# A change to a kernel

A Trainium2 kernel in Tile. Each change is traced through the code before it is run; then its result is given, and at the end why.

## The inputs

From the reference program:

~~~python
kernel_name = 'mk_conv_attn_hybrid_d2_conv_nchw128_9bfef1'
~~~

The reference program's inputs, by name, type and shape:

~~~text
x: float32 [4, 128, 64, 64]
L0_conv_seed_tok_w: float32 [8, 128]
L0_conv_seed_tok_b: float32 [8]
L0_conv_seed_detok_w: float32 [128, 8]
L0_conv_seed_detok_b: float32 [128]
L0_conv_sm_in_w: float32 [66, 8]
L0_conv_sm_in_b: float32 [66]
L0_conv_sm_conv_w: float32 [48, 3]
L0_conv_sm_conv_b: float32 [48]
L0_conv_sm_A_log: float32 [2]
L0_conv_sm_D: float32 [2]
L0_conv_sm_dt_bias: float32 [2]
L0_conv_sm_rms_w: float32 [16]
L0_conv_sm_out_w: float32 [8, 16]
L0_conv_cm_in_w: float32 [2, 196, 16]
L0_conv_cm_in_b: float32 [2, 196]
L0_conv_cm_conv_w: float32 [2, 160, 3]
L0_conv_cm_conv_b: float32 [2, 160]
L0_conv_cm_A_log: float32 [2, 4]
L0_conv_cm_D: float32 [2, 4]
L0_conv_cm_dt_bias: float32 [2, 4]
L0_conv_cm_rms_w: float32 [2, 32]
L0_conv_cm_out_w: float32 [2, 16, 32]
L0_conv_cross_W: float32 [8, 8]
L0_conv_norm1_w: float32 [128]
L0_conv_norm1_b: float32 [128]
L0_conv_norm2_w: float32 [128]
L0_conv_norm2_b: float32 [128]
L0_conv_fc1_w: float32 [256, 128]
L0_conv_fc1_b: float32 [256]
L0_conv_dw_w: float32 [256, 1, 3, 3]
L0_conv_dw_b: float32 [256]
L0_conv_fc2_w: float32 [128, 256]
L0_conv_fc2_b: float32 [128]
L0_conv_skip_scale: float32 [1]
L1_attn_Wq: float32 [128, 128]
L1_attn_bq: float32 [128]
L1_attn_Wk: float32 [128, 128]
L1_attn_bk: float32 [128]
L1_attn_Wv: float32 [128, 128]
L1_attn_bv: float32 [128]
L1_attn_gamma: float32 [128]
L1_attn_beta: float32 [128]
L1_attn_Wo: float32 [128, 128]
L1_attn_bo: float32 [128]
L1_ffn_router_w: float32 [128, 8]
L1_ffn_router_b: float32 [8]
L1_ffn_expert_w: float32 [8, 128, 128]
L1_ffn_expert_b: float32 [8, 128]
~~~

## The kernel

This version passes the check below. Parts that the changes do not touch are left out, as marked.

~~~python
from contextlib import ExitStack
from itertools import islice
import numpy as np
import concourse.bass as bass
import concourse.tile as tile
from concourse import mybir
from concourse.masks import make_identity
F32 = mybir.dt.float32
F32R = mybir.dt.float32r
U32 = mybir.dt.uint32
AF = mybir.ActivationFunctionType
ALU = mybir.AluOpType
AX = mybir.AxisListType
ENG = mybir.EngineType
PSUM = bass.MemoryType.PSUM
NBATCH, C, IMG = 4, 128, 64
L = IMG * IMG
LB = 512
NBLK = L // LB
Q = 64
NT = LB // Q
NU = NT // 2
# ... lines 23 to 28 left out
        self.nh, self.n, self.nl = nh, n, nl
        self.row0, self.rows = row0, rows
        self.ng = nl // 4
        self.np = nl // 2
        self.di = nh * 8
        self.iB, self.iC, self.ix, self.iz, self.idt = 0, 384, 768, 1344, 1536
# ... lines 35 to 39 left out
def pack_mamba(s, in_w, in_b, conv_w, conv_b, A_log, D, dt_bias, rms_w, out_w):
    di, n = s.di, s.n
    W = np.zeros((4, 2, 16, s.nw), np.float32)
# ... lines 43 to 45 left out
    inT = in_w.T
    r = slice(0, s.rows)
    def col(at, n):
        return slice(at, at + n)
    for q in range(2):
        for k in range(3):
            for at, o in ((s.iB, di), (s.iC, di + n)):
                to = col(at + 128 * k + 64 * q, n)
                W[:, q, r, to] = inT[:, di + o:di + o + n]
                taps[:, to] = conv_w[o:o + n, k]
            to = col(s.ix + 192 * k + 64 + 32 * q, di)
            W[:, q, r, to] = inT[:, di:2 * di]
            taps[:, to] = conv_w[:di, k]
# ... lines 59 to 66 stand in the diff
    out = out.reshape(128, -1)
    W = W.reshape(128, -1)
    def put(name, stride, v):
# ... lines 70 to 83 left out
def cat(parts):
    at, where, arrays = 0, {}, []
    for name, a in parts:
        a = np.asarray(a, np.float32).reshape(a.shape[0], -1)
        if a.shape[0] < 128:
            a = np.concatenate([a, np.zeros((128 - a.shape[0], a.shape[1]), np.float32)])
        where[name] = (at, at + a.shape[1])
        arrays.append(a)
        at += a.shape[1]
# ... lines 93 to 102 stand in the diff
    pm = one[:, None, None] & (lane[:, None, None] // 2 == np.arange(4)[:, None]) & (
        head[:, None, None] == np.arange(4)[None, None])
    parts = [
        ("avg", np.full((128, 128), 1.0 / 128)),
        ("ms", (part[:, None] // 32 == part[None] // 32) / 32.0),
        ("mix", (part[:, None] % 16 == np.arange(16)[None])),
        ("two", (part % 32 < 2)[:, None]),
        ("iota", np.tile(np.arange(NEXP), (128, 1))),
        ("reset", np.tile(np.arange(LB) % Q != 0, (128, 1))),
# ... lines 112 to 128 stand in the diff
    def lk(name):
        return np.asarray(a["L0_conv_" + name])
    def at(name):
# ... lines 132 to 134 left out
    const, wc = constants()
# ... lines 136 to 140 left out
    tok = np.zeros((128, 32), np.float32)
# ... lines 142 to 167 left out
class Cols:
    def __init__(self, t, where):
        self.t, self.where = t, where
    def __call__(self, name, rows=None):
        lo, hi = self.where[name]
        return self.t[:, lo:hi] if rows is None else self.t[rows, lo:hi]
class Shared:
    def __init__(self, nc, const, ident, eps, fix):
        self.nc, self.const, self.ident, self.eps = nc, const, ident, eps
        self.xp = []
        for i in range(4):
# ... lines 179 to 184 stand in the diff
def run(*gens):
    live = [[g, 0, n] for g, n in gens]
    while live:
        e = min(live, key=lambda e: (e[1] + 1) / e[2])
# ... lines 189 to 197 left out
class Mamba:
    def __init__(self, sh, spec, name, w, cols, fix):
        self.sh, self.s, self.name = sh, spec, name
# ... lines 201 to 205 left out
        self.W = sh.wp.tile([128, 2048], F32R, tag="W", name="W_" + name)
        lo = slice(64, 128)
        for at in range(0, s.nw, LB):
# ... lines 209 to 221 left out
        self.bias = {}
# ... lines 223 to 232 left out
    def col(self, name):
        i = MCOLS.index(name)
        return self.cols[:, i:i + 1]
    def reset(self):
        nc, s = self.sh.nc, self.s
        self.first = True
        nc.gpsimd.memset(self.halo, 0.0)
        self.last = self.sh.work.tile([128, s.np * 32], F32, tag="last_" + self.name, name="last0_" + self.name)
        nc.gpsimd.memset(self.last, 0.0)
    def silu(self, out, d, kind, first):
        nc, bs = self.sh.nc, self.bias[kind]
        nc.scalar.activation(out, d, AF.Silu, bias=bs[:, 2:3])
# ... lines 245 to 251 stand in the diff
        ng, npr = s.ng, s.np
        it["turn"] = sh.turn
        sh.turn += 1
        it["first"], self.first = self.first, False
# ... lines 256 to 258 left out
        for k in range(4):
            src = hl[k % 2]
            if s.row0 == 16:
                pieces = [(32 * k, 32, src.rearrange("(p r) l -> r p l", r=32))]
            else:
                q4 = src.rearrange("(p q r) l -> q r p l", q=2, r=32)
# ... lines 265 to 272 stand in the diff
                             start=p == 0, stop=p == npr - 1)
        u = work.tile([128, LB], F32, tag="u", bufs=1, name="u")
        nc.scalar.activation(u, pd, AF.Abs, bias=self.bdt)
        rl = work.tile([128, LB], F32, tag="rl", bufs=1, name="rl")
# ... lines 277 to 309 stand in the diff
                         start=True, stop=True)
# ... lines 311 to 316 stand in the diff
        it["sdT"] = []
        for U in range(NU // 2):
            sdT = work.tile([128, ng, 8, 8], F32, tag="sdT", bufs=4, name="sdT")
            nc.vector.tensor_copy(sdT.rearrange("s g a r -> s a g r"),
                                  pt[:, 2 * U:2 * U + 2, :].rearrange("s u (j r) -> s (u j) r", r=32)[
# ... lines 322 to 328 stand in the diff
        ng, npr, first = s.ng, s.np, it["first"]
        n = 4 * npr
        x4, W = it["x4"], self.w
# ... lines 332 to 334 left out
        xs = big.tile([128, NU, ng, 2 * Q], F32, tag="xs", bufs=1, name="xs")
# ... lines 336 to 357 left out
        for kind, iw, out in (("B", s.iB, Bc), ("C", s.iC, Cc)):
            for i in range(npr // 2):
                d = sh.wide("ps_" + kind)
                for r in range(2):
                    for k in range(3):
                        nc.tensor.matmul(paired(d[:, r, :]), lhsT=W(iw + 128 * k),
                                         rhs=rhs(2 * i + r, k), start=k == 0, stop=k == 2)
                self.silu(out[:, 2 * i:2 * i + 2, :], d, kind, first)
        nc.scalar.preload_act_table_set(LNEXP)
# ... lines 367 to 373 stand in the diff
        for c in range(2):
            nc.scalar.copy(cd[:, c, 0:n], it["cds"][:, 0:n, None, NU * c:NU * c + NU].to_broadcast([128, n, 8, NU]))
        yield
        Bt = Bc.rearrange("p a (t l) -> p a t l", l=Q)
        Ct = Cc.rearrange("p a (t l) -> p a t l", l=Q)
# ... lines 379 to 381 left out
        for U in range(NU // 2):
            sdr = it["sdT"][U]
            bt = sh.wide("pt_b").rearrange("s b (a n) -> s b a n", n=128)[:, :, 0:npr, :]
            for i in range(2):
                for p in range(npr):
                    nc.tensor.transpose(bt[:, i, p, :], pair(Bc[:, p], 2 * U + i), sh.ident)
# ... lines 388 to 393 stand in the diff
                    nc.tensor.transpose(pt[:, g, i, :], xs[:, 2 * U + i, g, :], sh.ident)
            xT = pt.rearrange("s g u (j x) -> s (g u j) x", j=4)
# ... lines 396 to 400 left out
            xds.append(xd)
            xp = sh.xp[2 * (it["turn"] % 2) + U]
            xpf = xp.rearrange("s g a x -> s (g a) x")
            for f in range(2):
                nc.vector.tensor_mul(xpf[:, 0:m, 32 * f:32 * f + 16].rearrange("s a (h d) -> s a h d", d=8),
# ... lines 406 to 412 stand in the diff
                    for g in range(ng):
                        for c in range(2):
                            t = 2 * (2 * U + i) + c
                            for q in range(2):
                                rows = slice(64 * q, 64 * q + 64)
# ... lines 418 to 424 stand in the diff
            gms.append(gm)
            yield
        it["gm"], it["xp"] = gms, xps
        m = 32 * npr
        S = sh.wide("ps_st").rearrange("p c (x u) -> p c x u", u=NU)[:, :, 0:m, :]
# ... lines 430 to 441 left out
        for c in range(2):
            before = prev.rearrange("p (a d) -> p a d", d=8) if c == 0 else (
                st[:, 0, :, NU - 1].rearrange("p (a d) -> p a d", d=8))
            if c == 1 or not first:
                inj = work.tile([128, 16, 8], F32, tag="inj", bufs=1, name="inj")
                (nc.vector if c else nc.gpsimd).tensor_mul(
                    inj[:, 0:n, :], before, it["cds"][:, 0:n, NT + c:NT + c + 1].to_broadcast([128, n, 8]))
                nc.vector.tensor_add(S[:, c, :, 0], S[:, c, :, 0], inj[:, 0:n, :].rearrange("p a d -> p (a d)"))
            nc.vector.tensor_tensor_scan(
                st[:, c].rearrange("p x u -> p (x u)"), cd[:, c, 0:n].rearrange("p a d u -> p (a d u)"),
                S[:, c].rearrange("p x u -> p (x u)"), 0.0, ALU.mult, ALU.add)
# ... lines 453 to 458 stand in the diff
            for c in range(2):
                for lane in range(s.nl):
                    g, j, p, q = lane // 4, lane % 4, lane // 2, lane % 2
                    rows, t = slice(64 * q, 64 * q + 64), NU * c + u
                    state = prev[rows, 32 * p:32 * p + 32] if t == 0 else (
                        st[rows, (t - 1) // NU, 32 * p:32 * p + 32, (t - 1) % NU])
                    nc.tensor.matmul(dv[32 * j:32 * j + 32, u, g, c, :], lhsT=state, rhs=Ct[rows, p, 2 * u + c, :],
                                     start=True, stop=True)
        y = y.rearrange("p u g x -> p (u g x)")
        nc.vector.tensor_mul(y, d, y)
# ... lines 469 to 518 stand in the diff
                            j = 2 * k + jj
                            for c in range(2):
                                rows = slice(64 * c, 64 * c + 64)
                                nc.tensor.matmul(pyv[32 * j:32 * j + 32, c, :, Q * g:Q * g + Q],
                                                 lhsT=it["xp"][U][rows, g, 4 * i + j, 16 * f:16 * f + 32],
                                                 rhs=e[rows, jj, 2 * f:2 * f + 2, Q * g:Q * g + Q],
                                                 start=f == 0, stop=f == 1)
            for f, name in enumerate(("even", "odd")):
                for c in range(2):
                    nc.vector.scalar_tensor_tensor(y4[:, u, :, c, :], pyv[:, c, f, :].rearrange("p (g l) -> p g l", g=ng),
# ... lines 529 to 552 stand in the diff
        for g in range(ng):
            nc.tensor.matmul(po.rearrange("p (c u l) -> p c u l", c=2, l=Q), lhsT=self.wo[:, g, :], rhs=yg[:, g],
                             start=g == 0, stop=g == ng - 1)
        out(po)
        yield
def rsqrt(nc, out, in_, eps):
    nc.scalar.activation(out, in_, AF.Ln, bias=eps)
    nc.scalar.activation(out, out, AF.Exp, scale=-0.5)
def layer_norm(nc, pool, ps, avg, out, x, eps, tag):
    pm = ps("ps_mean")
    nc.tensor.matmul(pm, lhsT=avg, rhs=x, start=True, stop=True)
    nc.vector.tensor_sub(out, x, pm)
    r = pool.tile([128, LB], F32, tag=tag, name="ln_r")
    nc.scalar.activation(r, out, AF.Square)
    pv = ps("ps_var")
    nc.tensor.matmul(pv, lhsT=avg, rhs=r, start=True, stop=True)
    r = pool.tile([128, LB], F32, tag=tag, name="ln_r")
# ... lines 570 to 572 left out
def group_norm(nc, const, fix, tmp, ps, x, eps):
    mean = fix.tile([128, NBATCH], F32, name="gn_mean")
    var = fix.tile([128, NBATCH], F32, name="gn_var")
    for b in range(NBATCH):
        xb = tmp.tile([128, L], F32, tag="gnx", name="gnx")
        (nc.sync if b % 2 == 0 else nc.scalar).dma_start(out=xb, in_=x[b])
        st = tmp.tile([128, NBLK, 6], F32, tag="bn", name="bn")
        for k in range(NBLK):
            nc.vector.bn_stats(st[:, k, :], xb[:, k * LB:(k + 1) * LB])
        mv = tmp.tile([128, 2], F32, tag="mv", name="mv")
        nc.vector.bn_aggr(mv, st)
        nc.vector.tensor_copy(mean[:, b:b + 1], mv[:, 0:1])
        nc.vector.tensor_copy(var[:, b:b + 1], mv[:, 1:2])
    pm = ps("ps_gm")[:, 0:NBATCH]
    nc.tensor.matmul(pm, lhsT=const("grp"), rhs=mean, start=True, stop=True)
    shift = fix.tile([128, NBATCH], F32, name="gn_shift")
    nc.vector.tensor_copy(shift, pm)
    nc.vector.tensor_sub(mean, mean, shift)
    nc.vector.tensor_mul(mean, mean, mean)
    nc.vector.tensor_add(var, var, mean)
    pv = ps("ps_gv")[:, 0:NBATCH]
    nc.tensor.matmul(pv, lhsT=const("grp"), rhs=var, start=True, stop=True)
    scale = fix.tile([128, NBATCH], F32, name="gn_scale")
    rsqrt(nc, scale, pv, eps)
    nc.vector.scalar_tensor_tensor(shift, shift, -1.0, scale, ALU.mult, ALU.mult)
    return scale, shift
def blk(k):
    return slice(k * LB, (k + 1) * LB)
def layer0(tc, T, td, const, ident, eps, where, batches):
    nc = tc.nc
    with ExitStack() as ctx:
        fix = ctx.enter_context(tc.tile_pool(name="fix0", bufs=1))
        psw = ctx.enter_context(tc.tile_pool(name="psw", bufs=2, space=PSUM))
        dram = ctx.enter_context(tc.tile_pool(name="dram0", bufs=1, space=bass.MemoryType.DRAM))
        def ps(name):
            return psw.tile([128, LB], F32, tag="w", name=name)
        pbt = fix.tile(list(T["pb"].shape), F32, name="pb")
        nc.gpsimd.dma_start(out=pbt, in_=T["pb"])
# ... lines 611 to 620 stand in the diff
        wmix = fix.tile([128, 8, 16], F32, name="wmix")
        with tc.tile_pool(name="mixing", bufs=1) as tmp:
            ws = tmp.tile([128, 8], F32, name="ws")
            m = tmp.tile([128, 1], F32, name="ws_m")
# ... lines 625 to 633 left out
        work = ctx.enter_context(tc.tile_pool(name="work", bufs=2))
        big = ctx.enter_context(tc.tile_pool(name="big", bufs=2))
        sh.work, sh.big, sh.ps = work, big, ps
        sh.wp = ctx.enter_context(tc.tile_pool(name="wp", bufs=2))
        sh.psd = ctx.enter_context(tc.tile_pool(name="psd", bufs=2, space=PSUM))
        sh.psy = ctx.enter_context(tc.tile_pool(name="psy", bufs=1, space=PSUM))
        gfd = dram.tile([128, L], F32, name="gfd")
        def load(b, k):
# ... lines 642 to 655 stand in the diff
                nc.sync.dma_start(out=hl[i], in_=t.bitcast(F32))
            return hl
        mamba = {}
        def branch(name):
            if name not in mamba:
                mamba[name] = Mamba(sh, SEED if name == "seed" else CASC, name, T["w_" + name], T["c_" + name], fix)
# ... lines 662 to 685 stand in the diff
                nc.sync.dma_start(out=gfd[:, blk(self.k)], in_=gf)
            def front(self):
                return self.m.front(self.it)
            def before(self):
                return gfd[:, blk(self.k)]
            def back(self):
                if self.i != 0:
                    self.ys = work.tile([128, LB], F32, tag="ys", name="ys")
                    nc.sync.dma_start(out=self.ys, in_=self.before())
                return self.m.back(self.it, self.done)
# ... lines 696 to 740 stand in the diff
                                               accum_out=sums[b][:, k:k + 1])
                nc.sync.dma_start(out=td[b, :, blk(k)], in_=ys)
        def ffn(b):
            outs, accs = {}, {}
            gmix = work.tile([128, 1], F32, tag="gmix", name="gmix")
            tot = work.tile([128, 1], F32, tag="tot", name="tot")
            nc.vector.tensor_reduce(tot, sums.pop(b), AX.X, ALU.add)
            pg = ps("ps_mix")[:, 0:1]
# ... lines 749 to 776 stand in the diff
                w1 = P("fc1").rearrange("p (g o) -> p g o", g=2)
                accs[k] = []
                for g in range(2):
# ... lines 780 to 782 left out
                    if k == NBLK - 1:
                        nc.gpsimd.memset(h[:, 9, :], 0.0)
# ... lines 785 to 799 stand in the diff
                        tap = h[:, i // 3:i // 3 + 8, i % 3:i % 3 + IMG]
                        w = P("dw")[:, 9 * g + i:9 * g + i + 1]
                        if i == 0:
# ... lines 803 to 822 stand in the diff
                nc.sync.dma_start(out=td[b, :, blk(k)], in_=t)
                yield
            for k in range(NBLK + 2):
                if k < NBLK:
                    yield from merge(k)
                if k > 1:
# ... lines 829 to 836 stand in the diff
            if n < len(every):
                items.append(Cascade(every[n][0], 0, every[n][1]))
# ... lines 839 to 854 stand in the diff
                    run((pending, FFN))
                pending = ffn(items[s - 1].b)
        run((pending, FFN))
def layer1(tc, T, td, const, ident, eps, where, out, batches):
# ... lines 859 to 861 left out
    with ExitStack() as ctx:
        fix = ctx.enter_context(tc.tile_pool(name="fix1", bufs=1))
        kvp = ctx.enter_context(tc.tile_pool(name="kv", bufs=3))
        work = ctx.enter_context(tc.tile_pool(name="work1", bufs=2))
        dram = ctx.enter_context(tc.tile_pool(name="dram1", bufs=2, space=bass.MemoryType.DRAM))
# ... lines 867 to 869 left out
        def ps(name):
            return psm.tile([128, LB], F32, tag="m", name=name)
        pct = fix.tile(list(T["pc"].shape), F32, name="pc")
        nc.scalar.dma_start(out=pct, in_=T["pc"])
        P = Cols(pct, where["pc"])
# ... lines 875 to 879 left out
        nc.vector.tensor_copy(ones2, const("two").to_broadcast([128, 128]))
# ... lines 881 to 886 left out
        ctx.enter_context(tc.manual_schedule(engines={ENG.PE, ENG.DVE, ENG.Pool}))
        qscale = 1.0 / float(np.sqrt(np.float32(HD)))
        qds, kds, vds, cds = {}, {}, {}, {}
        def tmp(tag, name=None, bufs=2, dtype=F32):
# ... lines 891 to 899 left out
            pm = ps("ps_mean")
            nc.tensor.matmul(pm, lhsT=const("avg"), rhs=tk, start=True, stop=True)
# ... lines 902 to 906 left out
            pv = ps("ps_var")
            nc.tensor.matmul(pv, lhsT=const("avg"), rhs=r, start=True, stop=True)
# ... lines 909 to 978 left out
            nc.tensor.matmul(pm, lhsT=const("avg"), rhs=tk, start=True, stop=True)
# ... lines 980 to 985 left out
            nc.tensor.matmul(pv, lhsT=const("avg"), rhs=r, start=True, stop=True)
# ... lines 987 to 1062 left out
        def load(u):
            if u >= len(units):
                return
            b, h, k = units[u]
            if h == 0 and k == 0:
                while ahead or todo:
                    if not ahead:
                        ahead.append(start(todo.pop(0)))
                    advance(ahead)
            k4 = kvp.tile([128, L], F32R, tag="k4", name="k4")
            for j in range(4):
                nc.sync.dma_start(out=k4[32 * j:32 * j + 32, :].bitcast(F32),
                                  in_=kds[b][j // 2, HD * h:HD * h + HD, :])
            q4 = work.tile([128, LB], F32R, tag="q4", bufs=5, name="q4")
            for j in range(4):
                nc.sync.dma_start(out=q4[32 * j:32 * j + 32, :].bitcast(F32),
                                  in_=qds[b][j % 2, HD * h:HD * h + HD, blk(k)])
            V = kvp.tile([128, NQT, HD], F32, tag="V", name="V")
            nc.sync.dma_start(out=V.rearrange("p t d -> p (t d)"), in_=vds[b][h])
            k4s[u], q4s[u], Vs[u] = k4, q4, V
# ... lines 1083 to 1179 left out
        PREP = 10 * NBLK
        todo, live = [], []
# ... lines 1182 to 1191 left out
        pending, sums, budget = None, [], 0.0
# ... lines 1193 to 1229 left out
        for _, task in timed:
            next(task)
        behind += [start(task) for _, task in soon]
        while behind:
            advance(behind)
def emit(tc, T, where, out, batches=range(NBATCH), layers=(0, 1), td=None):
# ... lines 1236 to 1243 stand in the diff
        eps = cp.tile([128, 1], F32, name="eps")
        nc.gpsimd.memset(eps, 1e-5)
        if td is None:
            dram = ctx.enter_context(tc.tile_pool(name="dram", bufs=1, space=bass.MemoryType.DRAM))
            td = dram.tile([NBATCH, C, L], F32, name="td")
# ... lines 1249 to 1256 left out
    arrays, where = pack_inputs(inputs)
    T = {k: nc.dram_tensor(f"in_{k}", v.shape, F32, kind="ExternalInput").ap() for k, v in arrays.items()}
# ... lines 1259 to 1263 left out
~~~

## The check

Each version is built for the chip and then run in the instruction-level simulator with its race detector on. The run must end, and the outputs must be finite and agree with the reference within bounds. A version can fail by a data race, a semaphore race, a deadlock, NaN or inf, wrong values, a read of memory that it has not written, or a refusal by the build. The simulator fills memory that was never written with NaN and refuses most reads of bytes that still belong to an earlier tile. Tile gives a tile its slot at its first write; tiles of one tag take their slots in the order in which the code first writes them, while other ready work may be reordered; a deadlock over slots is found when the kernel is built. The race detector takes semaphore waits and drains, with what follows from them, as order. Queue order serves between TensorE's matmuls and transposes, except in the row-tile case below; on another engine it does not order a compute instruction's write after an earlier compute instruction's read, whatever the distance. It also counts as data races, when nothing orders them, two engines on one PSUM bank and 32-partition quadrant, reads included; two matmuls from different row tiles of one tiling mode into one bank and quadrant; and two Pool instructions in which different Q7 cores both read or both write the same 16 partitions, the cores being counted from each operand's start partition. A wait on an engine's compute instruction covers its earlier compute instructions. Most reads of SBUF or PSUM bytes last written under another tensor's name are refused, padding included.

## Change 1, to the kernel above

~~~diff
--- before.py
+++ after.py
@@ -59,8 +59,9 @@
         W[:, q, r, col(s.iz + 64 + 32 * q, di)] = inT[:, :di]
         for p in range(s.np):
             g, j = (2 * p + q) // 4, (2 * p + q) % 4
-            for role in range(2):
-                W[:, q, r, col(s.idt + 128 * p + 32 * j + 8 * g + 4 * role, s.nh)] = inT[:, 2 * di + 2 * n:]
+            for copy in range(4):
+                to = col(s.idt + 128 * p + 32 * j + 16 * (copy // 2) + 8 * g + 4 * (copy % 2), s.nh)
+                W[:, q, r, to] = inT[:, 2 * di + 2 * n:]
     for lane in range(s.nl):
         g, j = lane // 4, lane % 4
         out[32 * j:32 * j + di, g, s.row0 * lane:s.row0 * lane + s.rows] = out_w.T
@@ -93,10 +94,9 @@
     return np.ascontiguousarray(np.concatenate(arrays, 1)), where
 def constants():
     part = np.arange(128)
-    j, g, role, head = part // 32, part % 32 // 8, part % 8 // 4, part % 4
-    live = g < 2
-    one = live & (role == 0)
-    two = live & (role == 1)
+    j, half, g, role, head = part // 32, part % 32 // 16, part % 16 // 8, part % 8 // 4, part % 4
+    first, second = role == 0, role == 1
+    one = first & (half == 0)
     lane = 4 * g + j
     hp_head = (part % 32) // 8
     heads, groups = np.arange(4)[None], np.arange(2)[None]
@@ -112,17 +112,18 @@
         ("sel", one[:, None] & (lane[:, None] % 2 == part[None] // 64)),
         ("pm", (pm.reshape(128, 16, 1) & (np.arange(NT + 2) % NU != 0)[None, None] | (
             pm.reshape(128, 16, 1) & (np.arange(NT + 2) >= NT)[None, None]))),
-        ("rep0", one[:, None] & (g == 0)[:, None] & (j[:, None] == part[None] // 32) & (head[:, None] == hp_head[None])),
-        ("rep1", one[:, None] & (g == 1)[:, None] & (j[:, None] == part[None] // 32) & (head[:, None] == hp_head[None])),
-        ("ra", one[:, None] & (head[:, None] == heads)),
-        ("rb", two[:, None] & (head[:, None] == heads)),
-        ("la", -1.0 * (two[:, None] & (g[:, None] == groups))),
-        ("lb", one[:, None] & (g[:, None] == groups)),
-        ("s_side", two[:, None]),
+        ("ra", first[:, None] & (head[:, None] == heads)),
+        ("rb", second[:, None] & (head[:, None] == heads)),
+        ("la", -1.0 * (second[:, None] & (g[:, None] == groups))),
+        ("lb", first[:, None] & (g[:, None] == groups)),
+        ("low", -1.0 * (half == 1)[:, None]),
+        ("s_side", second[:, None]),
         ("even", (hp_head % 2 == 0)[:, None]),
         ("odd", (hp_head % 2 == 1)[:, None]),
         ("tri", np.arange(Q)[None] >= part[:, None] % Q),
         ("grp", (part[:, None] // 4 == part[None] // 4) / 4.0),
+        ("rep0", first[:, None] & (g == 0)[:, None] & (j[:, None] == part[None] // 32) & (head[:, None] == hp_head[None])),
+        ("rep1", first[:, None] & (g == 1)[:, None] & (j[:, None] == part[None] // 32) & (head[:, None] == hp_head[None])),
     ]
     return cat(parts)
 def pack_inputs(a):
@@ -179,6 +180,8 @@
             xp = fix.tile([128, 2, 8, 48], F32, name=f"xp{i}")
             nc.gpsimd.memset(xp, 0.0)
             self.xp.append(xp)
+        self.lt = fix.tile([128, 2, 2, 256], F32R, name="lt")
+        nc.gpsimd.memset(self.lt.bitcast(F32), 0.0)
         self.turn = 0
     def wide(self, name):
         return self.psd.tile([128, 2, LB], F32, tag="d", name=name)
@@ -245,7 +248,7 @@
         if first:
             for i in range(2):
                 nc.scalar.activation(out[:, :, i:i + 1], d[:, :, i:i + 1], AF.Silu, bias=bs[:, i:i + 1])
-    PREP = 7
+    PREP = 12
     def prep(self, it, hl):
         sh, s, nc = self.sh, self.s, self.sh.nc
         big, work, const = sh.big, sh.work, sh.const
@@ -265,8 +268,9 @@
                 pieces = [(32 * k + 16 * q, 16, q4[q, 0:16]) for q in range(2)]
             for to, n, piece in pieces:
                 nc.sync.dma_start(out=x4[to:to + n, :, 2:].bitcast(F32), in_=piece)
+        yield
+        yield
         nc.gpsimd.tensor_copy(self.halo, x4[:, :, LB:].bitcast(F32))
-        yield
         pd = sh.ps("ps_dt")
         for p in range(npr):
             nc.tensor.matmul(paired(pd), lhsT=self.w(s.idt + 128 * p), rhs=taps(x4, p, 2),
@@ -277,33 +281,40 @@
         nc.scalar.activation(rl, pd, AF.Relu, bias=self.bdt)
         yield
         nc.scalar.activation(u, u, AF.Exp, scale=-1.0)
+        yield
         w1 = work.tile([128, LB], F32, tag="w1", bufs=1, name="w1")
         nc.vector.tensor_scalar(w1, u, 1.0, None, ALU.add)
         yield
         sd = work.tile([128, LB], F32, tag="sd", bufs=1, name="sd")
         nc.scalar.activation(sd, w1, AF.Ln)
         nc.vector.scalar_tensor_tensor(w1, w1, 1.0, u, ALU.subtract, ALU.subtract)
-        nc.gpsimd.tensor_sub(rl, rl, w1)
+        nc.vector.tensor_sub(rl, rl, w1)
         yield
         nc.vector.tensor_add(sd, sd, rl)
         nc.vector.tensor_scalar(rl, sd, self.A, None, ALU.mult)
-        acs = work.tile([128, LB], F32, tag="acs", bufs=3, name="acs")
+        acs = work.tile([128, LB], F32, tag="acs", bufs=1, name="acs")
         nc.vector.tensor_tensor_scan(acs, const("reset"), rl, 0.0, ALU.mult, ALU.add)
-        it["acs"] = acs
         acs3 = acs.rearrange("p (c l) -> p c l", l=Q)
+        yield
+        hi = work.tile([128, LB], F32R, tag="w1", bufs=1, name="ah")
+        nc.scalar.copy(hi, acs)
         u3 = u.rearrange("p (c l) -> p c l", l=Q)
         nc.gpsimd.tensor_sub(u3, acs3[:, :, Q - 1:Q].to_broadcast([128, NT, Q]), acs3)
-        yield
-        nc.scalar.activation(u, u, AF.Exp, scale=const("s_side"))
-        nc.vector.tensor_mul(sd, sd, u)
         cde = work.tile([128, NT + 2], F32, tag="cde", name="cde")
         ends = acs.rearrange("p (u c l) -> p c u l", c=2, l=Q)[:, :, :, Q - 1]
         nc.scalar.activation(cde[:, 0:NT].rearrange("p (c u) -> p c u", c=2), ends, AF.Exp)
         nc.scalar.activation(cde[:, NT:], ends[:, :, 0], AF.Exp)
+        yield
+        a2 = work.tile([128, LB], F32R, tag="a2", bufs=3, name="a2")
+        nc.vector.scalar_tensor_tensor(a2, hi.bitcast(F32), const("low"), acs, ALU.mult, ALU.add)
+        it["a2"] = a2
+        nc.scalar.activation(u, u, AF.Exp, scale=const("s_side"))
         n = 4 * npr
         cdx = work.tile([128, 16, NT + 2], F32, tag="cdx", bufs=1, name="cdx")
         nc.gpsimd.tensor_mul(cdx[:, 0:n, :], cde[:, None, :].to_broadcast([128, n, NT + 2]),
                              const("pm").rearrange("p (a t) -> p a t", a=16)[:, 0:n, :])
+        yield
+        nc.vector.tensor_mul(sd, sd, u)
         yield
         pd = sh.ps("ps_cd")[:, 0:n * (NT + 2)]
         nc.tensor.matmul(pd, lhsT=const("sel"), rhs=cdx[:, 0:n, :].rearrange("p a b -> p (a b)"),
@@ -311,6 +322,7 @@
         cds = work.tile([128, 16, NT + 2], F32, tag="cds", name="cds")
         nc.vector.tensor_copy(cds[:, 0:n, :].rearrange("p a t -> p (a t)"), pd)
         it["cds"] = cds
+        yield
         pt = sh.ps("pt_sd").rearrange("s (u r) -> s u r", r=128)
         for u in range(NU):
             nc.tensor.transpose(pt[:, u, :], sd[:, 2 * u * Q:2 * (u + 1) * Q], sh.ident)
@@ -322,7 +334,7 @@
                                       :, :, 0:8 * ng].rearrange("s a (g r) -> s a g r", r=8))
             it["sdT"].append(sdT.rearrange("s g a r -> s (g a) r"))
         yield
-    FRONT = 8
+    FRONT = 10
     def front(self, it):
         sh, s, nc = self.sh, self.s, self.sh.nc
         big, work, const = sh.big, sh.work, sh.const
@@ -367,7 +379,7 @@
         yield
         d = sh.wide("ps_ea")
         for g in range(ng):
-            nc.tensor.matmul(d[:, g, :], lhsT=const(f"rep{g}"), rhs=it["acs"], start=True, stop=True)
+            nc.tensor.matmul(d[:, g, :], lhsT=sh.rep[g], rhs=it["a2"], start=True, stop=True)
         y = big.tile([128, NU, ng, 2 * Q], F32, tag="y", bufs=2, name="y")
         nc.scalar.activation(by_tile(y), d[:, 0:ng, :].rearrange("p g (u x) -> p g u x", u=NU), AF.Exp)
         cd = work.tile([128, 2, 16, 8, NU], F32, tag="cd", bufs=1, name="cd")
@@ -388,6 +400,7 @@
             bT = work.tile([128, 2, npr, 128], F32, tag="bT", name="bT")
             nc.scalar.copy(bT, bt)
             bTs.append(bT)
+            yield
             pt = sh.ps("pt_x").rearrange("s (g u x) -> s g u x", g=2, u=2)[:, 0:ng]
             for i in range(2):
                 for g in range(ng):
@@ -406,7 +419,6 @@
                                      xT[:, :, 16 * f:16 * f + 16].rearrange("s a (h d) -> s a h d", d=8),
                                      sdr[:, :, 2 * f:2 * f + 2, None].to_broadcast([128, m, 2, 8]))
             xps.append(xp)
-            yield
             d = sh.wide("ps_g")[:, :, 0:256 * ng].rearrange("s q (u h g l) -> s q u h g l", u=2, h=2, g=ng)
             for i in range(2):
                 for jj in range(2):
@@ -418,7 +430,7 @@
                                 nc.tensor.matmul(d[64 * c:64 * c + 64, q, i, jj, g, :],
                                                  lhsT=Bt[rows, 2 * g + jj, t, :], rhs=Ct[rows, 2 * g + jj, t, :],
                                                  start=True, stop=True)
-            gm = work.tile([128, 2, 2, 2, ng * Q], F32, tag="gm", bufs=4, name="gm")
+            gm = work.tile([128, 2, 2, 2, ng * Q], F32, tag="gm", bufs=3, name="gm")
             nc.vector.tensor_mul(gm.rearrange("s q u h (g l) -> s q (u h g) l", l=Q),
                                  d.rearrange("s q u h g l -> s q (u h g) l"),
                                  const("tri")[:, None, None, :].to_broadcast([128, 2, 4 * ng, Q]))
@@ -453,6 +465,8 @@
         self.last = work.tile([128, s.np * 32], F32, tag="last_" + self.name, name="last_" + self.name)
         nc.gpsimd.tensor_copy(self.last[:, :, None], st[:, 1, :, NU - 1:NU])
         yield
+        self.sides(it, 0)
+        yield
         d = sh.wide("ps_yo").rearrange("p b x -> p (b x)")[:, 0:NT * ng * Q]
         dv = d.rearrange("p (u g c l) -> p u g c l", u=NU, g=ng, c=2)
         for u in range(NU):
@@ -469,50 +483,55 @@
         nc.vector.scalar_tensor_tensor(y, xs.rearrange("p u g x -> p (u g x)"), self.col("D"), y, ALU.mult, ALU.add)
         it["y"], it["zs"] = y, zs.rearrange("p u g x -> p (u g x)")
         yield
-    BACK = 13
+    def sides(self, it, U):
+        sh, ng, nc = self.sh, self.s.ng, self.sh.nc
+        a3 = it["a2"].bitcast(F32).rearrange("p (u c l) -> p u c l", c=2, l=Q)[:, 2 * U:2 * U + 2]
+        rt = sh.work.tile([128, 4, 2, 2, Q], F32R, tag="rt", bufs=1, name="rt")
+        for h in range(4):
+            nc.scalar.activation(rt[:, h], a3, AF.Identity, bias=sh.const("rb")[:, h:h + 1],
+                                 scale=sh.const("ra")[:, h:h + 1])
+        for g in range(ng):
+            for i in range(2):
+                live = sh.lt[:, g, i].rearrange("p (c x) -> p c x", x=128)[:, :, 0:Q]
+                nc.scalar.activation(live, a3[:, i], AF.Identity, bias=sh.const("lb")[:, g:g + 1],
+                                     scale=sh.const("la")[:, g:g + 1])
+        it["rt"] = rt
+    BACK = 12
     def back(self, it, out):
         sh, s, nc = self.sh, self.s, self.sh.nc
         work, const, ng = sh.work, sh.const, s.ng
-        acs3 = it["acs"].rearrange("p (u c l) -> p u c l", c=2, l=Q)
         y, zs = it["y"], it["zs"]
         y4 = y.rearrange("p (u g c l) -> p u g c l", u=NU, g=ng, c=2)
-        es, rl = {}, {}
+        es = {}
         def exponentials(u):
-            U, i = divmod(u, 2)
-            if i == 0:
-                a3 = acs3[:, u:u + 2]
-                rt = work.tile([128, 4, 2, 2, Q], F32, tag="rt", bufs=1, name="rt")
-                for h in range(4):
-                    nc.vector.tensor_scalar(rt[:, h], a3, const("ra")[:, h:h + 1], const("rb")[:, h:h + 1],
-                                            ALU.mult, ALU.add)
-                lt = work.tile([128, ng, 2, 2, Q], F32, tag="lt", bufs=1, name="lt")
+            i = u % 2
+            rt = it["rt"]
+            ds = [sh.wide("ps_d") for _ in range(2)]
+            for j2 in range(2):
                 for g in range(ng):
-                    nc.vector.tensor_scalar(lt[:, g], a3, const("la")[:, g:g + 1], const("lb")[:, g:g + 1],
-                                            ALU.mult, ALU.add)
-                rl[U] = rt, lt
-            rt, lt = rl[U]
-            ds = [sh.wide("ps_d") for _ in range(2)]
-            for g in range(ng):
-                for j in range(4):
-                    rows = slice(32 * j, 32 * j + 32)
-                    dv = ds[j // 2][:, j % 2, 0:256 * ng].rearrange("s (h g l) -> s h g l", h=4, g=ng)
-                    for c in range(2):
-                        nc.tensor.matmul(dv[64 * c:64 * c + 64, :, g, :], lhsT=lt[rows, g, i, c, :],
-                                         rhs=rt[rows, :, i, c, :], start=True, stop=True)
+                    for j in (2 * j2, 2 * j2 + 1):
+                        rows = slice(32 * j, 32 * j + 32)
+                        dv = ds[j2][:, j % 2, 0:256 * ng].rearrange("s (h g l) -> s h g l", h=4, g=ng)
+                        for c in range(2):
+                            nc.tensor.matmul(dv[:, :, g, :], lhsT=sh.lt[rows, g, i, Q * c:Q * c + 128],
+                                             rhs=rt[rows, :, i, c, :], start=c == 0, stop=c == 1)
             es[u] = []
             for k in range(2):
                 e = work.tile([128, 2, 4, ng * Q], F32, tag="e", bufs=E_BUFS, name="e")
                 nc.scalar.activation(e.rearrange("s j h x -> s j (h x)"), ds[k][:, :, 0:256 * ng], AF.Exp)
                 es[u].append(e)
+        def weigh(u):
+            U, i = divmod(u, 2)
+            for k, e in enumerate(es[u]):
+                for jj in range(2):
+                    nc.vector.scalar_tensor_tensor(
+                        e[:, jj], e[:, jj], 1.0,
+                        it["gm"][U][:, jj, i, k:k + 1, :].to_broadcast([128, 4, ng * Q]), ALU.min, ALU.mult)
         def within(u):
             U, i = divmod(u, 2)
             py = sh.psy.tile([128, 2, LB], F32, tag="y", name="py")
             pyv = py[:, :, 0:128 * ng].rearrange("p c (h x) -> p c h x", h=2)
             for k, e in enumerate(es.pop(u)):
-                for jj in range(2):
-                    nc.vector.scalar_tensor_tensor(
-                        e[:, jj], e[:, jj], 1.0,
-                        it["gm"][U][:, jj, i, k:k + 1, :].to_broadcast([128, 4, ng * Q]), ALU.min, ALU.mult)
                 for g in range(ng):
                     for f in range(2):
                         for jj in range(2):
@@ -529,24 +548,31 @@
                                                    const(name), y4[:, u, :, c, :], ALU.mult, ALU.add)
         exponentials(0)
         yield
+        exponentials(1)
+        weigh(0)
+        self.sides(it, 1)
+        yield
         for u in range(NU):
+            within(u)
             if u + 1 < NU:
-                exponentials(u + 1)
-                yield
-            within(u)
+                weigh(u + 1)
+            if u + 2 < NU:
+                exponentials(u + 2)
             yield
         n = NT * ng * Q
         nc.gpsimd.tensor_mul(zs, y, zs)
         yield
         nc.scalar.activation(y, zs, AF.Square)
+        yield
         d = sh.wide("ps_ms").rearrange("p b x -> p (b x)")[:, 0:n]
         for i in range(ng):
             nc.tensor.matmul(d[:, i * LB:(i + 1) * LB], lhsT=const("ms"), rhs=y[:, i * LB:(i + 1) * LB],
                              start=True, stop=True)
-        yield
         nc.scalar.activation(y, d, AF.Ln, bias=sh.eps, scale=4.0 / s.nh)
         nc.scalar.activation(y, y, AF.Exp, scale=-0.5)
+        yield
         nc.vector.scalar_tensor_tensor(y, zs, self.col("rms"), y, ALU.mult, ALU.mult)
+        yield
         yield
         yg = y.rearrange("p (u g c l) -> p g c u l", u=NU, g=ng, c=2)
         po = sh.ps("ps_out")
@@ -611,10 +637,13 @@
         P = Cols(pbt, where["pb"])
         sh = Shared(nc, const, ident, eps, fix)
         with tc.tile_pool(name="gn", bufs=2) as tmp:
-            lo, hi = where["const"]["grp"]
-            grp = tmp.tile([128, 128], F32, name="grp")
-            nc.gpsimd.dma_start(out=grp, in_=T["const"][:, lo:hi])
-            scale, shift = group_norm(nc, lambda name: grp, fix, tmp, ps, T["x"], eps)
+            lo = where["const"]["grp"][0]
+            more = tmp.tile([128, 384], F32, name="more")
+            nc.gpsimd.dma_start(out=more, in_=T["const"][:, lo:lo + 384])
+            scale, shift = group_norm(nc, lambda name: more[:, 0:128], fix, tmp, ps, T["x"], eps)
+            rep = fix.tile([128, 256], F32R, name="rep")
+            nc.vector.tensor_copy(rep, more[:, 128:384])
+            sh.rep = [rep[:, 0:128], rep[:, 128:256]]
         h1 = [fix.tile([128, 10, 66], F32, name=f"h1_{i}") for i in range(2)]
         for t in h1:
             nc.gpsimd.memset(t, 0.0)
@@ -642,14 +671,14 @@
             xin = work.tile([128, LB], F32, tag="xg", bufs=3, name="xin")
             nc.sync.dma_start(out=xin, in_=T["x"][b, :, blk(k)])
             return xin
-        def normed(b, k):
-            xg = load(b, k)
-            nc.vector.tensor_scalar(xg, xg, scale[:, b:b + 1], shift[:, b:b + 1], ALU.mult, ALU.add)
-            return xg
-        def halves(x):
-            hl = dram.tile([2, 128, LB], F32, tag="hl", bufs=8, name="hl")
+        def normed(b, xg):
+            nc.scalar.activation(xg, xg, AF.Identity, bias=shift[:, b:b + 1], scale=scale[:, b:b + 1])
+        def high(x):
             hi = work.tile([128, LB], F32R, tag="hi", bufs=1, name="hi")
             nc.scalar.copy(hi, x)
+            return hi
+        def low(x, hi):
+            hl = dram.tile([2, 128, LB], F32, tag="hl", bufs=8, name="hl")
             lo = work.tile([128, LB], F32R, tag="lo", bufs=1, name="lo")
             nc.vector.tensor_sub(lo, x, hi.bitcast(F32))
             for i, t in enumerate((hi, lo)):
@@ -662,24 +691,28 @@
             return mamba[name]
         class Seed:
             def __init__(self, k):
-                self.k, self.i, self.last = k, None, False
-            def prep(self):
-                k, it = self.k, {}
-                self.it = it
-                self.m = branch("seed")
-                if k == 0:
-                    self.m.reset()
+                self.k, self.i, self.last, self.name = k, None, False, "seed"
+            def outer(self):
+                k = self.k
+                xs = [load(b, k) for b in range(2)]
+                yield
                 pg = ps("ps_tok")
                 for b in range(NBATCH):
-                    nc.tensor.matmul(pg[32 * b:32 * b + 32, :], lhsT=P("tok"), rhs=normed(b, k),
-                                     start=True, stop=True)
+                    normed(b, xs[b])
+                    nc.tensor.matmul(pg[32 * b:32 * b + 32, :], lhsT=P("tok"), rhs=xs[b], start=True, stop=True)
+                    if b < 2:
+                        xs.append(load(b + 2, k))
                 g = work.tile([128, LB], F32, tag="xg", bufs=3, name="g")
                 nc.vector.tensor_scalar(g, pg, P("tokb"), None, ALU.add)
                 nc.sync.dma_start(out=gfd[:, blk(k)], in_=g)
                 yield
-                hl = halves(g)
-                yield
-                yield from self.m.prep(it, hl)
+                self.hl = low(g, high(g))
+                yield
+            def prep(self):
+                self.m, self.it = branch(self.name), {}
+                if self.k == 0:
+                    self.m.reset()
+                return self.m.prep(self.it, self.hl)
             def done(self, po):
                 gf = self.ys
                 nc.vector.tensor_add(gf, po, gf)
@@ -696,45 +729,46 @@
         sums, mids = {}, {}
         class Cascade(Seed):
             def __init__(self, b, i, k):
-                self.b, self.i, self.k = b, i, k
+                self.b, self.i, self.k, self.name = b, i, k, f"casc{i}"
                 self.last = i == 1 and k == NBLK - 1
+            def outer(self):
+                b, k = self.b, self.k
+                if self.i == 1:
+                    return
+                xg = load(b, k)
+                yield
+                normed(b, xg)
+                yield
+                pm = ps("ps_mean")
+                nc.tensor.matmul(pm, lhsT=const("avg"), rhs=xg, start=True, stop=True)
+                nc.vector.tensor_sub(xg, xg, pm)
+                yield
+                r = work.tile([128, LB], F32, tag="sq", name="ln_r")
+                nc.scalar.activation(r, xg, AF.Square)
+                yield
+                pv = ps("ps_var")
+                nc.tensor.matmul(pv, lhsT=const("avg"), rhs=r, start=True, stop=True)
+                rsqrt(nc, r, pv, eps)
+                yield
+                nc.vector.tensor_mul(xg, xg, r)
+                nc.vector.tensor_scalar(xg, xg, P("n1w"), P("n1b"), ALU.mult, ALU.add)
+                nc.sync.dma_start(out=td[b, :, blk(k)], in_=xg)
+                yield
+                self.hl = low(xg, high(xg))
+                yield
             def prep(self):
                 b, i, k = self.b, self.i, self.k
-                self.it = {}
-                self.m = branch(f"casc{i}")
-                if k == 0:
-                    self.m.reset()
                 if i == 1:
+                    self.hl = mids.pop((b, k))
                     if k == 0:
                         sums[b] = work.tile([128, NBLK], F32, tag="sums", name="sums")
-                    hl = mids.pop((b, k))
-                    yield from self.m.prep(self.it, hl)
-                    return
-                xg = normed(b, k)
-                pm = ps("ps_mean")
-                nc.tensor.matmul(pm, lhsT=const("avg"), rhs=xg, start=True, stop=True)
-                xn = xg
-                nc.vector.tensor_sub(xn, xg, pm)
-                yield
-                r = work.tile([128, LB], F32, tag="sq", name="ln_r")
-                nc.scalar.activation(r, xn, AF.Square)
-                pv = ps("ps_var")
-                nc.tensor.matmul(pv, lhsT=const("avg"), rhs=r, start=True, stop=True)
-                yield
-                rsqrt(nc, r, pv, eps)
-                nc.vector.tensor_mul(xn, xn, r)
-                nc.vector.tensor_scalar(xn, xn, P("n1w"), P("n1b"), ALU.mult, ALU.add)
-                nc.sync.dma_start(out=td[b, :, blk(k)], in_=xn)
-                yield
-                hl = halves(xn)
-                yield
-                yield from self.m.prep(self.it, hl)
+                return super().prep()
             def before(self):
                 return td[self.b, :, blk(self.k)]
             def done(self, po):
                 b, k = self.b, self.k
                 if self.i == 0:
-                    mids[b, k] = halves(po)
+                    mids[b, k] = low(po, high(po))
                     return
                 ys = self.ys
                 nc.vector.scalar_tensor_tensor(ys, ys, P("skip"), po, ALU.mult, ALU.add,
@@ -749,28 +783,34 @@
             nc.tensor.matmul(pg, lhsT=wmix.rearrange("p a b -> p (a b)"), rhs=tot, start=True, stop=True)
             nc.vector.tensor_scalar(gmix, pg, 1.0 / L, None, ALU.mult)
             yield
+            pm = ps("ps_gmix")[:, 0:1]
+            nc.tensor.matmul(pm, lhsT=const("avg"), rhs=gmix, start=True, stop=True)
+            nc.vector.tensor_sub(gmix, gmix, pm)
             def merge(k):
                 y = work.tile([128, LB], F32, tag="outs", bufs=3, name="outs")
                 outs[k] = y
                 nc.sync.dma_start(out=y, in_=td[b, :, blk(k)])
-                nc.vector.tensor_scalar(y, y, gmix, None, ALU.add)
+                yield
+                yield
                 pm = ps("ps_mean")
                 nc.tensor.matmul(pm, lhsT=const("avg"), rhs=y, start=True, stop=True)
-                nc.vector.tensor_sub(y, y, pm)
+                nc.vector.scalar_tensor_tensor(y, y, gmix, pm, ALU.add, ALU.subtract)
                 yield
                 r = work.tile([128, LB], F32, tag="sq", name="ln_r")
                 nc.scalar.activation(r, y, AF.Square)
+                gf = work.tile([128, LB], F32, tag="ys", name="gf8")[0:8, :]
+                nc.sync.dma_start(out=gf, in_=gfd[32 * b:32 * b + 8, blk(k)])
+                xg = load(b, k)
+                yield
                 pv = ps("ps_var")
                 nc.tensor.matmul(pv, lhsT=const("avg"), rhs=r, start=True, stop=True)
-                gf = work.tile([128, LB], F32, tag="gf8", bufs=1, name="gf8")[0:8, :]
-                nc.sync.dma_start(out=gf, in_=gfd[32 * b:32 * b + 8, blk(k)])
-                yield
                 rsqrt(nc, r, pv, eps)
+                yield
                 nc.vector.tensor_mul(y, y, r)
+                normed(b, xg)
                 pd = ps("ps_det")
                 nc.tensor.matmul(pd, lhsT=P("detok", slice(0, 8)), rhs=gf, start=True, stop=True)
                 nc.vector.scalar_tensor_tensor(y, y, P("n2w"), pd, ALU.mult, ALU.add)
-                xg = normed(b, k)
                 nc.vector.scalar_tensor_tensor(y, y, bias2, xg, ALU.add, ALU.add)
                 yield
             def conv(k):
@@ -785,15 +825,16 @@
                     b1 = P("fc1_b")[:, g:g + 1]
                     ph = ps("ps_h")
                     nc.tensor.matmul(ph, lhsT=w1[:, g, :], rhs=outs[k], start=True, stop=True)
-                    nc.vector.tensor_scalar(h[:, 1:9, 1:65], ph.rearrange("p (r w) -> p r w", w=IMG),
-                                            b1, None, ALU.add)
+                    nc.scalar.activation(h[:, 1:9, 1:65], ph.rearrange("p (r w) -> p r w", w=IMG), AF.Identity, bias=b1)
+                    ph = ps("ps_hh")
                     for row, src, at in ((0, k - 1, LB - IMG), (9, k + 1, 0)):
                         if not 0 <= src < NBLK:
                             continue
-                        ph = ps("ps_hh")[:, 0:IMG]
-                        nc.tensor.matmul(ph, lhsT=w1[:, g, :], rhs=outs[src][:, at:at + IMG],
+                        to = IMG * (row // 9)
+                        nc.tensor.matmul(ph[:, to:to + IMG], lhsT=w1[:, g, :], rhs=outs[src][:, at:at + IMG],
                                          start=True, stop=True)
-                        nc.vector.tensor_scalar(h[:, row, 1:65], ph, b1, None, ALU.add)
+                        nc.scalar.activation(h[:, row, 1:65], ph[:, to:to + IMG], AF.Identity, bias=b1)
+                    yield
                     acc = work.tile([128, LB], F32, tag="acc", name="acc")
                     a3 = acc.rearrange("p (r w) -> p r w", w=IMG)
                     for i in range(9):
@@ -803,20 +844,20 @@
                             nc.vector.tensor_scalar(a3, tap, w, P("dw_b")[:, g:g + 1], ALU.mult, ALU.add)
                         else:
                             nc.vector.scalar_tensor_tensor(a3, tap, w, a3, ALU.mult, ALU.add)
-                        if i == 4:
+                        if i % 3 == 2:
                             yield
                     accs[k].append(acc)
-                    yield
             def close(k):
                 acc = accs.pop(k)
                 for a in acc:
                     nc.scalar.activation(a, a, AF.Gelu_apprx_tanh)
                 nc.scalar.preload_act_table_set(LNEXP)
+                xin = load(b, k)
+                yield
                 pf = ps("ps_f")
                 for g in range(2):
                     nc.tensor.matmul(pf, lhsT=P("fc2")[:, 128 * g:128 * g + 128], rhs=acc[g],
                                      start=g == 0, stop=g == 1)
-                xin = load(b, k)
                 t = work.tile([128, LB], F32, tag="ys", name="t")
                 nc.vector.scalar_tensor_tensor(t, pf, P("fc2_b"), outs[k], ALU.add, ALU.add)
                 nc.gpsimd.tensor_add(t, t, xin)
@@ -829,8 +870,8 @@
                     yield from close(k - 2)
                 if 0 < k <= NBLK:
                     yield from conv(k - 1)
-        FFN = 1 + 8 * NBLK
-        ctx.enter_context(tc.manual_schedule(engines={ENG.Activation}))
+        FFN = 1 + 16 * NBLK
+        ctx.enter_context(tc.manual_schedule(engines={ENG.Activation, ENG.PE, ENG.DVE, ENG.Pool}))
         items = [Seed(k) for k in range(NBLK)]
         every = [(b, k) for b in batches for k in range(NBLK)]
         for n in range(len(every) + 2):
@@ -839,16 +880,18 @@
             if n > 1:
                 items.append(Cascade(every[n - 2][0], 1, every[n - 2][1]))
         pending = None
-        for s in range(-1, len(items) + 1):
+        for s in range(-2, len(items) + 1):
             gens = []
             if 0 < s:
                 gens.append((items[s - 1].back(), Mamba.BACK))
             if 0 <= s < len(items):
                 gens.append((items[s].front(), Mamba.FRONT))
-            if s + 1 < len(items):
-                gens.append((items[s + 1].prep(), Mamba.PREP + 4))
+            if 0 <= s + 1 < len(items):
+                gens.append((items[s + 1].prep(), Mamba.PREP))
+            if s + 2 < len(items):
+                gens.append((items[s + 2].outer(), 7))
             if pending is not None:
-                gens.append((islice(pending, 5), 5))
+                gens.append((islice(pending, 9), 9))
             run(*gens)
             if 0 < s and items[s - 1].last:
                 if pending is not None:
@@ -1236,8 +1279,8 @@
     nc = tc.nc
     with ExitStack() as ctx:
         cp = ctx.enter_context(tc.tile_pool(name="const", bufs=1))
-        ct = cp.tile(list(T["const"].shape), F32, name="const_sb")
-        nc.gpsimd.dma_start(out=ct, in_=T["const"])
+        ct = cp.tile([128, where["const"]["grp"][0]], F32, name="const_sb")
+        nc.gpsimd.dma_start(out=ct, in_=T["const"][:, 0:where["const"]["grp"][0]])
         const = Cols(ct, where["const"])
         ident = cp.tile([128, 128], F32, name="ident")
         make_identity(nc, ident)
~~~

### Trace

1. Hunks in order.
 - `pack_mamba`: dt weights get four copies at 16*half+8*g+4*role.
 - `constants`: row meaning gains `half`; new `low`; `rep0`/`rep1` move behind `grp`.
 - `Shared`: fixed F32R `lt` [128,2,2,256], zeroed.
 - `prep`: more yields, `acs` bufs 3→1, `hi` under tag `w1`, new `a2` bufs 3.
 - `front`: `rep` matmul reads `a2`; yields move; `gm` bufs 4→3; `sides(it,0)` added.
 - `sides`/`back`: rt and lt built on ScalarE, M=128 matmuls accumulating over c, `weigh` split out, exponentials two ahead.
 - `layer0`: `more`, `rep`; `normed`, `high`, `low`; `outer` generators; eager `prep`.
 - `ffn`: centred `gmix`, gf8 under tag `ys`, shared `ps_hh`, more yields.
 - manual order now also covers PE, DVE and Pool; loop starts at -2; const tile is truncated at `grp`.

2. Does the weight column stay inside W? idt=1536; largest p is 3, j=3: 1536+384+96+16+8+4+nh. With nh=4 that ends at 2048, exactly the tile width.

3. Does the split keep the decay? Half 0 has `low`=0, so `a2` is acs rounded to F32R. Half 1 has -1, so it is acs minus `hi`. In `rt`, role 0 rows of head h carry a, role 1 rows carry 1. In `lt`, role 0 rows of group g carry 1, role 1 rows carry -a. Summing 32 rows gives (hi+lo)_l-(hi+lo)_s. `rep0` uses `first` in both halves, so it also adds hi and lo. `pm` and `sel` use `one`, half 0 alone, so nothing doubles. `sdT` takes `0:8*ng` of each 32, again half 0.
 This needs the bias and A columns to be filled in rows 16..31 of each block. Lines 70 to 83 are left out; that is unsettled.

4. What does the shifted lhsT read? `live` is columns 0:64 and 128:192 of 256. c=0 takes 0:128: data, zeros. c=1 takes 64:192: zeros, data. Columns 64:128 come from the Pool memset under the same tile. So partitions 0-63 receive c=0 plus 0, and 64-127 receive 0 plus c=1.

5. Do the start flags destroy a neighbour? The Trainium skill's PSUM page says a start clears written-bits over the whole bank for the quadrants touched. In one bank the order is g0 c0 (start), g0 c1, g1 c0 (start), g1 c1. g0 is complete before g1 clears, and it is never added to again. The other j of the pair goes to `j % 2`, another bank. Thus each bank sees one row tile while the tile lives, and a later tile waits for the exp read.

6. Is the one `lt` overwritten early? Back segment 2 issues `exponentials(1)` and then `self.sides(it, 1)`; the writes wait for the PE reads through the tile history. The next item's `sides(it, 0)` is front segment 8 (key 0.8), after `exponentials(3)` in back segment 4 (0.333). `it["rt"]` is replaced only after exponentials 0 and 1 have been traced. rt bufs=1 follows the same order, so no cycle on ACT.

7. gm with three slots under manual DVE order: item n holds two, item n+1's first takes the third, its second needs item n's gm[0]. The last reader of that is `weigh(1)` in back segment 3, key 3/12=0.25. Front's second gm write is segment 6, 6/10=0.6. For the last step no front exists. The write is later in DVE order, so it can wait safely.

8. a2: items in prep, front and back make three; back's last read is sides(1) at 0.167, prep's write at 9/12=0.75. `ah` on tag `w1` follows the last w1 read, `tensor_sub(rl, rl, w1)`, two segments earlier. acs has no reader outside prep now.

9. e buffers: exponentials 0 and 1 hold four tiles; segment 3 issues `within(0)` before `exponentials(2)`, so four suffice. Were E_BUFS 3, exponentials(1) would wait for a PE instruction behind front matmuls. E_BUFS stands in lines left out; the old order held four too, though PE was free then.

10. PSUM slots under PE order: `ps_ms` is now written and read by Ln in one segment; ds, bt, ea, g likewise. `ps_tok` spans four normed/matmul pairs in one segment. No printed tile waits across a yield for a reader queued behind another user of its tag.

11. xg, three slots: seed outer loads 0 and 1, then 2 after matmul 0, then 3 into slot 0's release, then g into slot 1's. Cascade outer holds one; ffn holds one at a time (merge, then close). `sq` has two slots for two users. `ys`: back holds one through the step, ffn holds gf8 or t, never both, since merge finishes before close. Two slots serve.

12. Eager prep: is `mids` ready? Item 8 is casc0 block 0, item 11 is casc1 block 0. Its back runs at s=9, the pop happens at s=10. At the tail the gap is again 3. Does `reset` overtake a front? k=7 of a branch is item j, k=0 of the next batch is j+2; reset runs at s=j+1, front j ran at s=j. Seed's hl: outer of item 0 at s=-2, prep at s=-1. All three are in trace order.

13. W tag has two slots for three branches: casc1 is built at s=10, seed's last back is s=8. Safe.

14. ffn values: y+gmix-mean(gmix)-mean(y) equals the centred sum. `ps_hh` at k=0 writes only columns 64:128 and reads those. Yields per block: 6+2+8=16, so 129 in all, against 16 steps of 9=144 for batches 0 and 1.

15. Constants: `rep0` and `rep1` directly follow `grp`, so 384 columns are right. `rep` is written by DVE as F32R before layer 0's first front. Remaining printed const names lie before `grp`.

16. Space per partition, ng=2: lt +4096, rep +1024, const about -1536, acs -4096, a2 +6144, gm -4096, old lt -2048, gf8 -2048. Net about -2560 bytes. PSUM pools are unchanged at eight banks.

17. Operand legality: the ScalarE Identity takes [128,1] scale and bias; the merge op has one PSUM input. `tensor_sub` in `low`, called with `po`, reads one PSUM tensor and one SBUF tensor. Pool touches SBUF only.

18. Weighing: no fault met on the printed lines. The riskiest access is the shifted `sh.lt[rows, g, i, Q * c:Q * c + 128]`, closed by the `nc.gpsimd.memset(self.lt.bitcast(F32), 0.0)` line and `start=c == 0`. Residual doubt: a slot deadlock through E_BUFS or hidden tiles, and the hidden bias/A rows. The forecast is that it passes.

Verdict before the run: it passes the check (chance of passing: 77 in 100).

### Result

The version passed the check. It also gave the right result on a Trainium2 chip.

## Why change 1 passed

A near version deadlocked:

~~~text
DeadlockException: Deadlock detected!
Tile ys_9110 (needed by I-9111, InstDMACopy from kernel.py::726) is waiting for a slot of tag 'ys' (without tag= or offset=, a tile's tag is its name) of pool 'work' (bufs=2); all of that tag's slots are held by ys_6448, ys_7779.
Tile xin_9197 (needed by I-9198, InstDMACopy from kernel.py::669) is waiting for a slot of tag 'xg' of pool 'work' (bufs=3); all of that tag's slots are held by xin_5192, xin_6535, xin_7866.
Tile hi_5764 (needed by I-5765, InstTensorCopy from kernel.py::675) is waiting for a slot of tag 'hi' (without tag= or offset=, a tile's tag is its name) of pool 'work' (bufs=1); all of that tag's slots are held by hi_5688.
[cut]
~~~

From that version to this one (the hunks that bear on the fault; 5 others are left out):

~~~diff
--- before.py
+++ after.py
@@ -704,7 +707,5 @@
                 nc.sync.dma_start(out=gfd[:, blk(k)], in_=g)
                 yield
-                hi = high(g)
-                yield
-                self.hl = low(g, hi)
+                self.hl = low(g, high(g))
                 yield
             def prep(self):
@@ -754,7 +755,5 @@
                 nc.sync.dma_start(out=td[b, :, blk(k)], in_=xg)
                 yield
-                hi = high(xg)
-                yield
-                self.hl = low(xg, hi)
+                self.hl = low(xg, high(xg))
                 yield
             def prep(self):
@@ -891,5 +890,5 @@
                 gens.append((items[s + 1].prep(), Mamba.PREP))
             if s + 2 < len(items):
-                gens.append((items[s + 2].outer(), 8))
+                gens.append((items[s + 2].outer(), 7))
             if pending is not None:
                 gens.append((islice(pending, 9), 9))
~~~

The `hi` tag has one slot and two users that can share a step. They are `Cascade.outer`, and `done` of a `casc0` item with `low(po, high(po))`. In this version each user writes `hi` and emits its `tensor_sub` and store in one segment, as in `self.hl = low(xg, high(xg))`. No other user's `hi` falls between.

The near version had `hi = high(xg)`, `yield`, `self.hl = low(xg, hi)`, with weight 8. The copy ran at 7/8. Back's last segment and outer's `low` both had key 12/12 = 8/8 = 1, and `min` takes back first, since it is listed first. At s=10, for example, back is item 9 (`casc0`) and outer is item 12 (`casc0`).

On the manually ordered DVE, back's subtraction then precedes outer's. It needs the new `hi`, whose slot waits for outer's subtraction behind it. The message shows this: `hi_5764` waits while `hi_5688` holds the slot. It names no owners, so assigning them to back and outer is likely, not shown. The waits on `ys` and `xg` are likely consequences.

The deciding rule comes from code and message: a tile's last reader must not be queued behind work that needs its slot. The shifted `lt` matmul also holds, through the zeroed gaps and `start=c == 0`.

The trace in hindsight. The forecast was right. Steps 7 to 11 did the right kind of work, testing slots against manual order, but never examined `hi`, the one-slot tag that broke the near version; step 11 treated `xg`, `sq` and `ys` only. Steps 4 and 5 settle the padded `lt` correctly. The front positions in steps 6 and 7 (0.8 and 0.6) fit the printed yields but rest on left-out lines. The result settles the doubts about `E_BUFS` and about the bias and A rows in step 3: neither makes this version fail.

To carry over. When generators are interleaved under a manual engine order, list every one-slot tag used by more than one generator. Check that no other user's write falls between its write and its last reader, working out the merge order with ties included.
